# A change to a kernel

A Trainium2 kernel in raw Bass. Each change is traced through the code before it is run; then its result is given, and at the end why.

## The inputs

From the reference program:

~~~python
kernel_name = 'mk_gnn_preln_d1_gnn_r8_425aab'
_drawn_inputs = setup_inputs
def setup_inputs(seed: int=0):
    np.random.seed(seed)
    _w = jnp.asarray
    def _rec_inputs():
        import jax
        import jax.numpy as jnp
        _gk = jax.random.key(seed)
        x = -0.000202 + 1 * jax.random.normal(jax.random.fold_in(_gk, 1), (12500, 128), jnp.float32)
        _s = jax.random.randint(jax.random.fold_in(_gk, 2), (100000,), 0, 12500, jnp.int32)
        _d = jax.random.randint(jax.random.fold_in(_gk, 3), (100000,), 0, 12500, jnp.int32)
        _loop = jnp.arange(12500, dtype=jnp.int32)
        src = jnp.concatenate([_s, _d, _loop])
        dst = jnp.concatenate([_d, _s, _loop])
        _o = jnp.argsort(dst, stable=True)
        src = src[_o]
        dst = dst[_o]
        edge_attr_16 = 0.000254156 + 0.999948 * jax.random.normal(jax.random.fold_in(_gk, 11), (212500, 16), jnp.float32)
        return (x, src, dst, edge_attr_16)
    x, src, dst, edge_attr_16 = _rec_inputs()
    def _L0_gnn_setup():
        import jax, jax.numpy as jnp
        import numpy as np
        N, E = (6250, 100000)
        D, ED, L = (128, 16, 3)
        key = jax.random.key(seed)
        ks = jax.random.split(key, 16)
        inp = {'x': jax.random.normal(ks[0], (N, D), jnp.float32), 'edge_index': jax.random.randint(ks[1], (2, E), 0, N, jnp.int64), 'edge_attr': jax.random.normal(ks[2], (E, ED), jnp.float32), 'enc_w': jax.random.normal(ks[3], (D, D), jnp.float32) / np.sqrt(D), 'enc_b': jnp.zeros((D,), jnp.float32), 'edge_w': jax.random.normal(ks[4], (L, ED, D), jnp.float32) / np.sqrt(ED), 'edge_b': jnp.zeros((L, D), jnp.float32), 'mlp_w1': jax.random.normal(ks[5], (L, D, 2 * D), jnp.float32) / np.sqrt(D), 'mlp_b1': jnp.zeros((L, 2 * D), jnp.float32), 'mlp_w2': jax.random.normal(ks[6], (L, 2 * D, D), jnp.float32) / np.sqrt(2 * D), 'mlp_b2': jnp.zeros((L, D), jnp.float32), 'eps': jnp.zeros((L,), jnp.float32), 'out_w': jax.random.normal(ks[7], (D * (L + 1), D), jnp.float32) / np.sqrt(D * (L + 1)), 'out_b': jnp.zeros((D,), jnp.float32)}
        return inp
    _L0_gnn_all = _L0_gnn_setup()
    _L0_gnn_in = {k: v for k, v in _L0_gnn_all.items() if k in ('enc_w', 'enc_b', 'edge_w', 'edge_b', 'mlp_w1', 'mlp_b1', 'mlp_w2', 'mlp_b2', 'eps', 'out_w', 'out_b')}
    del _L0_gnn_all
    return {'x': x, 'src': src, 'dst': dst, 'edge_attr_16': edge_attr_16, 'L0_gnn_enc_w': _L0_gnn_in['enc_w'], 'L0_gnn_enc_b': _L0_gnn_in['enc_b'], 'L0_gnn_edge_w': _L0_gnn_in['edge_w'], 'L0_gnn_edge_b': _L0_gnn_in['edge_b'], 'L0_gnn_mlp_w1': _L0_gnn_in['mlp_w1'], 'L0_gnn_mlp_b1': _L0_gnn_in['mlp_b1'], 'L0_gnn_mlp_w2': _L0_gnn_in['mlp_w2'], 'L0_gnn_mlp_b2': _L0_gnn_in['mlp_b2'], 'L0_gnn_eps': _L0_gnn_in['eps'], 'L0_gnn_out_w': _L0_gnn_in['out_w'], 'L0_gnn_out_b': _L0_gnn_in['out_b']}
def setup_inputs(seed=0):
    import zlib
    import numpy as np
    out = dict(_drawn_inputs(seed))
    spreads = {'L0_gnn_enc_b': (0.0, 0.1),
     'L0_gnn_edge_b': (0.0, 0.1),
     'L0_gnn_mlp_b1': (0.0, 0.1),
     'L0_gnn_mlp_b2': (0.0, 0.1),
     'L0_gnn_eps': (0.0, 0.1),
     'L0_gnn_out_b': (0.0, 0.1)}
    factors = {}
    for name, (base, spread) in spreads.items():
        noise = np.random.default_rng([zlib.crc32(name.encode()), seed]).standard_normal(out[name].shape)
        drawn = base * np.exp(spread * noise) if base else spread * noise
        out[name] = jnp.asarray(drawn.astype(out[name].dtype))
    for name, factor in factors.items():
        out[name] = (out[name] * factor).astype(out[name].dtype)
    return out
~~~

## The kernel

This version passes the check below. Parts that the changes do not touch are left out, as marked.

~~~python
import concourse.bass as bass
from concourse import mybir
from contextlib import ExitStack
P = 128
D = 128
KE = 16
WIN = 64
TG = 4
HB = 8
RING = 16
UT = 4
UC = UT * P
XP = 20
NE_PS = 3
NA_PS = 2
NHOT = 4
S0 = 32
N0 = 4
def gnn_kernel(nc, x_t, src_t, dst_t, dst_g, ea_t, enc_w, enc_b, edge_w, edge_b, w1, b1, w2, b2,
               eps, out_w, out_b, out, edges):
    f32, i32 = mybir.dt.float32, mybir.dt.int32
    ALU, ACT, AX = mybir.AluOpType, mybir.ActivationFunctionType, mybir.AxisListType
    NT = x_t.shape[1] // D
    NP = NT * P
    NI = NT // UT
    NTE = src_t.shape[1]
    NG = NTE // TG
    NB = NG // HB
    NBODY = NG // RING
    SPARE = NTE - -(-edges // P)
    L = w1.shape[0]
    HC = w1.shape[2] // D
    GR = 4
    KA = TG * KE + 1
    NPARTS = NT // XP
    assert NT % XP == 0 and XP % UT == 0 and NG % (2 * RING) == 0 and NG <= P * GR and HC == 2 and NI > 8
    assert SPARE < RING * TG and NI <= NB
    h_table = [nc.dram_tensor(f"h_table{u}", (NP, D), f32).ap() for u in range(2)]
    h_rows = [h.rearrange("(t p) d -> p t d", p=P) for h in h_table]
    spans_dram = nc.dram_tensor("spans", (2, NG), i32).ap()
    ctx = ExitStack()
    with ctx:
        def sb(name, shape, dt=f32):
            return ctx.enter_context(nc.sbuf_tensor(name, shape, dt))
        def sem(name):
            return ctx.enter_context(nc.semaphore(name))
        def sems(name, n):
            return [sem(f"{name}{i}") for i in range(n)]
        out_acc = sb("out_acc", [P, NT, D])
        agg_t = sb("agg_t", [P, NP + WIN])
        rows = sb("rows", [P, RING, TG, D])
# ... lines 52 to 57 left out
        spans_i = sb("spans_i", [NG // GR, 2, GR], i32)
        base_row = sb("base_row", [1, NG], i32)
        far_row = sb("far_row", [1, NG], i32)
        span_row = sb("span_row", [1, NG], i32)
        span_max = sb("span_max", [1, 1], i32)
        later_lo = [sb(f"later_lo{i}", [1, 2 * NB]) for i in range(2)]
        ends_i = sb("ends_i", [1, NI], i32)
        ends = sb("ends", [1, NI])
        block_i = sb("block_i", [1, NB], i32)
        block_f = sb("block_f", [1, NB])
# ... lines 68 to 71 left out
        iota_i = sb("iota_i", [P, WIN], i32)
        iota = sb("iota", [P, WIN])
        iota_far = sb("iota_far", [P, WIN])
        ident = sb("ident", [P, P])
        encw = sb("encw", [P, D])
        encb = sb("encb", [P, 1])
# ... lines 78 to 82 left out
        outw = sb("outw", [P, L + 1, D])
        outb = sb("outb", [P, D])
        eps1 = sb("eps1", [P, L + 1])
        lneps = sb("lneps", [P, 1])
        first_root = sb("first_root", [P, 1])
        mean = sb("mean", [P, NT])
        dif = sb("dif", [P, NT])
        var = sb("var", [P, NT])
        vs = sb("vs", [P, NT])
        std = sb("std", [P, NT])
        rstd = sb("rstd", [P, NT])
        nmr = sb("nmr", [P, NT])
        hid = sb("hid", [P, HC, UC])
        h_t = sb("h_t", [P, UC])
        h_n = sb("h_n", [P, UT, D])
        p_hn = [rows[:, u, :, :] for u in range(2)]
        p_turned = [rows[:, 2 + u, :, :].rearrange("p t d -> p (t d)") for u in range(2)]
        p_ht = [rows[:, 4 + u, :, :].rearrange("p t d -> p (t d)") for u in range(2)]
        p_rows = [rows[:, 6 + u, :, :] for u in range(2)]
        early = rows[:, 8:12, :, :].rearrange("p r t d -> p (r t d)")
        dst_n = early[0:NG // GR, :].bitcast(i32).rearrange("c (g e) -> c g e", g=GR)
        below = early[0:1, 0:NB * NI].rearrange("a (b i) -> a b i", i=NI)
        dst_i = rows[:, 12:16, :, :].rearrange("p r t d -> p (r t d)")[:, 0:NTE].bitcast(i32)
        hot_flat = onehot[:, :, :, :].rearrange("p r t w -> p (r t w)")
        base_all = hot_flat[:, 0:NG].bitcast(i32)
        stats = hot_flat[:, NG:NG + 6 * NT].rearrange("p (t s) -> p t s", s=6)
        bank = [ctx.enter_context(nc.psum_tensor(f"bank{i}", [P, 512], f32)) for i in range(8)]
        e_ps = bank[0:NE_PS]
        agg_ps = bank[NE_PS:NE_PS + NA_PS]
        iota_ps = bank[5][:, 0:WIN]
        zh_ps, zt_ps = bank[6], bank[7]
        turn_ps, enc_ps, back_ps = bank[0:2], bank[2:4], bank[4:6]
        s_par = sem("s_par")
        s_enc = sem("s_enc")
        s_edgew = sem("s_edgew")
# ... lines 118 to 120 left out
        s_span = sem("s_span")
        s_sp_out = sem("s_sp_out")
        s_sp_in = sem("s_sp_in")
# ... lines 124 to 128 left out
        s_stats = sem("s_stats")
        s_var = sem("s_var")
        s_std = sem("s_std")
        s_norm = sem("s_norm")
        p_norm_a = sem("p_norm_a")
        p_norm_g = sem("p_norm_g")
        p_turn = sem("p_turn")
        p_moved = sem("p_moved")
        p_enc = sem("p_enc")
        p_h = sem("p_h")
        p_kept = sem("p_kept")
        p_back = sem("p_back")
        p_copied = sem("p_copied")
        outb_added = sem("outb_added")
        o0_done = sem("o0_done")
        o0_added = sem("o0_added")
        seeded0 = sem("seeded0")
# ... lines 146 to 152 left out
        seeded = sem("seeded")
        o_added = sem("o_added")
        stored = sem("stored")
        p_stored = sems("p_stored", 2)
        s_w = sem("s_w")
        idx_in = sems("idx_in", 4)
        attr_in = sems("attr_in", 2)
        gathered = sems("gathered", RING)
        e_done = sem("e_done")
# ... lines 162 to 169 left out
        s_out = sem("s_out")
        s_passed = {eng.engine: sem(f"s_passed_{name}") for name, eng in (
            ("pool", nc.gpsimd), ("act", nc.scalar), ("pe", nc.tensor), ("dve", nc.vector))}
        N_PAR = 5
        N_CONST = 10
        block = ctx.enter_context(nc.Block())
        def take(eng, s, n):
            eng.wait_ge(s, n)
            eng.sem_clear(s)
        def wait_apart(eng, s, n):
            eng.wait_ge(s, n)
            eng.sem_inc(s_passed[eng.engine], 1)
        def load_extra(eng):
            eng.wait_ge(s_ready, 1)
            return eng.value_load(extra[0:1, 0:1], min_val=0, max_val=NP // WIN + 1)
        def far_passes(eng, n, one_pass, after=None):
            with eng.If(n > 0):
                with eng.Fori(0, n):
# ... lines 188 to 190 left out
        def load_unit(eng, hb):
            return eng.value_load(unit_at[0:1, bass.ds(hb, 1)], min_val=0, max_val=NI)
        def unit_before(unit):
            return nc.s_assert_within(unit - 1, 0, NI - 1, skip_runtime_bounds_check_because=(
                "the table holds 1 to NI or 0, and 0 is branched around"))
        def load_left(eng):
            return eng.value_load(unit_at[0:1, NB:NB + 1], min_val=0, max_val=NI)
        def nodes_left(eng, first, node_body):
            with eng.If(first < NI):
                with eng.Fori(first, NI) as i:
                    node_body(i)
        @block.sync
        def _(sp):
            def load_x(part):
                t = slice(part * XP, (part + 1) * XP)
                sp.dma_start(out_acc[:, t, :], x_t[:, t.start * D:t.stop * D].rearrange("p (t d) -> p t d", d=D))\
                  .then_inc(s_x[part], 16)
            for part in range(NPARTS):
                load_x(part)
                if part == 1:
                    sp.dma_start(dst_n, dst_g.rearrange("c (g e) -> c g e", g=GR)).then_inc(s_dst, 16)
            sp.dma_start(dst_i, dst_t).then_inc(s_dst_t, 16)
            sp.wait_ge(s_zeroed, 3)
            for j in range(TG):
                cols = slice(j * D, (j + 1) * D)
                sp.dma_start(edgew[j * KE:(j + 1) * KE, :, cols], edge_w.rearrange("l k n -> k l n"))\
                  .then_inc(s_edgew, 16)
                sp.dma_start(edgew[KA - 1:KA, :, cols], edge_b.rearrange("(a l) n -> a l n", a=1))\
                  .then_inc(s_edgew, 16)
            for i in range(NI):
                sp.wait_ge(p_copied, i + 1)
                sp.dma_start(h_rows[0][:, i * UT:(i + 1) * UT, :], p_rows[i % 2]).then_inc(p_stored[i % 2], 16)
            with sp.Fori(0, L) as l:
                def far_pass():
                    with sp.Fori(0, NG) as g:
                        take(sp, f_next, 1)
                        sp.dma_start(idx[0][:, 0:TG], src_t[:, bass.ds(g * TG, TG)]).then_inc(f_idx, 16)
                        sp.dma_start(attr[0][0:KA - 1, 0:P], ea_t[:, bass.ds(g * P, P)]).then_inc(f_attr, 16)
                with sp.Fori(0, NB // 4) as c:
                    for r in range(4):
                        b = c * 4 + r
                        m = l * NB + b
                        sp.wait_ge(summed, m * HB + (S0 - 3 * HB))
                        sp.dma_start(idx[r][:, :], src_t[:, bass.ds(b * (HB * TG), HB * TG)])\
                          .then_inc(idx_in[r], 16)
                        sp.wait_ge(e_done, m * HB + (S0 - HB))
                        sp.dma_start(attr[r % 2][0:KA - 1, :], ea_t[:, bass.ds(b * (HB * P), HB * P)])\
                          .then_inc(attr_in[r % 2], 16)
                far_passes(sp, load_extra(sp), far_pass)
            with sp.Fori(0, NI) as i:
                sp.wait_ge(o_added, i + ((L - 1) * NI + 1 + N0))
                sp.dma_start(out[:, bass.ds(i * (UT * D), UT * D)].rearrange("p (t d) -> p t d", d=D),
                             out_acc[:, bass.ds(i * UT, UT), :]).then_inc(s_out, 16)
            sp.wait_ge(s_out, 16 * NI)
        @block.gpsimd
        def _(g):
# ... lines 247 to 252 left out
            g.memset(lneps[:, :], 1e-5).then_inc(s_const, 1)
            g.memset(agg_t[:, NP:NP + WIN], 0.0).then_inc(s_const, 1)
            for i in range(2):
                g.memset(later_lo[i][:, NB:2 * NB], float(2 * NP)).then_inc(s_const, 1)
# ... lines 257 to 260 left out
            for i in range(2):
                g.memset(attr[i][:, :], 1.0).then_inc(s_zeroed, 1)
            for i in range(NI):
                if i % (XP // UT) == 0:
                    g.wait_ge(s_norm, i // (XP // UT) + 1)
                if i >= 2:
                    g.wait_ge(p_turn, i - 1)
                for j in range(1, UT):
                    t = i * UT + j
                    last = g.tensor_scalar(p_hn[i % 2][:, j, :], out_acc[:, t, :], rstd[:, t:t + 1], nmr[:, t:t + 1],
                                           ALU.mult, ALU.add)
                last.then_inc(p_norm_g, 1)
            def gather(l, dst, index):
                return g.indirect_dma_start(dst, None, h_table[l % 2], bass.IndirectOffsetOnAxis(ap=index, axis=0))
            for u in range(2):
                g.wait_ge(p_stored[u], (NI + 1 - u) // 2 * 16)
            for l in range(L):
                if l:
                    g.wait_ge(stored, l * NI * 16 + 16)
                def far_pass():
                    with g.Fori(0, NG):
                        take(g, f_idx, 16)
                        for j in range(TG):
                            gather(l, rows[:, 0, j, :], idx[0][:, j:j + 1]).then_inc(f_rows, 16)
                        g.wait_ge(f_rows, 16 * TG)
                        g.inc_swdge_sem([f_rows], [16 * TG], mode="sub")
                        g.sem_inc(f_got, 1)
# ... lines 288 to 300 left out
                                    g.inc_swdge_sem([gathered[slot]], [16], mode="add")
# ... lines 302 to 306 left out
        def _(act):
            for s in (hid_ready, h_ready):
                act.sem_inc(s, N0)
            act.dma_start(encw[:, :], enc_w).then_inc(s_enc, 16)
            act.dma_start(encb[:, :], enc_b).then_inc(s_enc, 16)
            act.dma_start(b1s[:, :], b1).then_inc(s_par, 16)
            act.dma_start(b2s[:, :], b2).then_inc(s_par, 16)
            act.dma_start(eps1[:, 0:L], eps.partition_broadcast(P)).then_inc(s_par, 16)
            act.dma_start(outw[:, :, :], out_w.rearrange("(l k) n -> k l n", k=D)).then_inc(s_par, 16)
            act.dma_start(outb[:, :], out_b.partition_broadcast(P)).then_inc(s_par, 16)
            act.wait_ge(s_const, N_CONST)
            nc.scalar.activation(first_root[:, :], lneps[:, :], ACT.Sqrt, bias=lneps[:, 0:1])
            def roots(part):
                t = slice(part * XP, (part + 1) * XP)
                act.wait_ge(s_var, part + 1)
                nc.scalar.activation(std[:, t], var[:, t], ACT.Sqrt, bias=lneps[:, 0:1]).then_inc(s_std, 1)
            def normalise(i):
                if i % (XP // UT) == 0:
                    act.wait_ge(s_norm, i // (XP // UT) + 1)
                if i >= 2:
                    act.wait_ge(p_turn, i - 1)
                for j in range(1):
                    t = i * UT + j
                    last = nc.scalar.activation(p_hn[i % 2][:, j, :], out_acc[:, t, :], ACT.Relu,
                                                bias=nmr[:, t:t + 1], scale=rstd[:, t:t + 1])
                last.then_inc(p_norm_a, 1)
            def take_h0(i):
                if i == 0:
                    act.wait_ge(s_enc, 32)
                act.wait_ge(p_enc, i + 1)
                if i >= 2:
                    act.wait_ge(p_back, i - 1)
                nc.scalar.activation(p_ht[i % 2], enc_ps[i % 2][:, :], ACT.Identity, bias=encb[:, 0:1])\
                  .then_inc(p_h, 1)
                nc.scalar.activation(agg_t[:, i * UC:(i + 1) * UC], enc_ps[i % 2][:, :], ACT.Identity,
                                     bias=encb[:, 0:1]).then_inc(p_kept, 1)
            roots(0)
            normalise(0)
            for i in range(NI):
                if i + 1 < NI:
                    normalise(i + 1)
                if i >= 1:
                    take_h0(i - 1)
                if i % (XP // UT) == 1 and i // (XP // UT) + 1 < NPARTS:
                    roots(i // (XP // UT) + 1)
            take_h0(NI - 1)
            act.wait_ge(s_span, 1)
            for i in range(2):
                act.dma_start(spans_dram[i, :].rearrange("(c g) -> c g", g=GR), spans_i[:, i, :])\
                   .then_inc(s_sp_out, 16)
            act.wait_ge(s_sp_out, 32)
            act.dma_start(base_row[:, :], spans_dram[0:1, :]).then_inc(s_sp_in, 16)
            act.dma_start(far_row[:, :], spans_dram[0:1, :]).then_inc(s_sp_in, 16)
            act.dma_start(span_row[:, :], spans_dram[1:2, :]).then_inc(s_sp_in, 16)
            act.dma_start(base_all, spans_dram[0, :].partition_broadcast(P)).then_inc(s_sp_in, 16)
            act.wait_ge(s_eps, 1)
            for i in range(NI):
                act.wait_ge(o0_done, i + 1)
                cols = agg_t[:, i * UC:(i + 1) * UC]
                nc.scalar.activation(cols, cols, ACT.Identity, scale=eps1[:, 0:1]).then_inc(seeded0, 1)
            def far_pass():
                with act.Fori(0, NG):
                    take(act, f_sum, 1)
                    nc.scalar.activation(rows[:, 0, :, :], rows[:, 0, :, :], ACT.Relu).then_inc(f_msg, 1)
            n_far = load_extra(act)
            def load_weights(l):
                act.dma_start(w1s[:, :], w1[l, :, :]).then_inc(s_w, 16)
                act.dma_start(w2s[:, :, :], w2[l, :, :].rearrange("(c p) n -> p c n", p=D))\
                   .then_inc(s_w, 16)
# ... lines 376 to 395 left out
                def node_body(i):
                    relu_z(i)
                    relu_h(i)
                    store(i)
# ... lines 400 to 414 left out
        def _(pe):
# ... lines 416 to 420 left out
            def turn(i):
                pe.wait_ge(p_norm_a, i + 1)
                pe.wait_ge(p_norm_g, i + 1)
                if i >= 2:
                    pe.wait_ge(p_moved, i - 1)
                for j in range(UT):
                    last = nc.tensor.transpose(turn_ps[i % 2][:, j * P:(j + 1) * P], p_hn[i % 2][:, j, :], ident[:, :])
                last.then_inc(p_turn, 1)
            def encode(i):
                if i == 0:
                    pe.wait_ge(s_enc, 32)
                pe.wait_ge(p_moved, i + 1)
                if i >= 2:
                    pe.wait_ge(p_kept, i - 1)
                nc.tensor.matmul(enc_ps[i % 2][:, :], encw[:, :], p_turned[i % 2], start=True, stop=True)\
                  .then_inc(p_enc, 1)
            def turn_back(i):
                pe.wait_ge(p_h, i + 1)
                if i >= 2:
                    pe.wait_ge(p_copied, i - 1)
                for j in range(UT):
                    last = nc.tensor.transpose(back_ps[i % 2][:, j * P:(j + 1) * P], p_ht[i % 2][:, j * P:(j + 1) * P],
                                               ident[:, :])
                last.then_inc(p_back, 1)
            turn(0)
            for i in range(NI):
                if i + 1 < NI:
                    turn(i + 1)
                encode(i)
                if i >= 1:
                    turn_back(i - 1)
            turn_back(NI - 1)
            for i in range(NI):
                if i == 0:
                    pe.wait_ge(s_par, 16 * N_PAR)
                    pe.wait_ge(p_kept, NI)
                    pe.wait_ge(p_copied, NI)
                if i >= 8:
                    pe.wait_ge(o0_added, i - 7)
                for j in range(UT):
                    cols = slice((i * UT + j) * P, (i * UT + j + 1) * P)
                    last = nc.tensor.matmul(bank[i % 8][:, j * D:(j + 1) * D], agg_t[:, cols], outw[:, 0, :],
                                            start=True, stop=True)
                last.then_inc(o0_done, 1)
            pe.wait_ge(o0_added, NI)
            pe.wait_ge(s_edgew, 32 * TG)
            def edge_terms(dst, cols, l):
                return nc.tensor.matmul(dst[:, :], cols, edgew[:, bass.ds(l, 1), :].rearrange("p a n -> p (a n)"),
                                        start=True, stop=True)
            def window_sums(dst, slot, hot_slot):
                for j in range(TG):
                    last = nc.tensor.matmul(dst[:, 0:WIN], rows[:, slot, j, :], onehot[:, hot_slot, j, :],
                                            start=(j == 0), stop=(j == TG - 1))
                return last
            n_far = load_extra(pe)
            with pe.Fori(0, L) as l:
                def far_pass():
                    with pe.Fori(0, NG):
                        take(pe, f_attr, 16)
                        edge_terms(e_ps[0], attr[0][:, 0:P], l).then_inc(f_e, 1)
                        take(pe, f_hot, 1)
                        take(pe, f_msg, 1)
                        window_sums(agg_ps[0], 0, 0).then_inc(f_agg, 1)
# ... lines 484 to 508 left out
                def node_body(i):
                    node_z(i)
                    node_h(i)
                    node_out(i)
# ... lines 513 to 549 left out
        def _(dve):
# ... lines 551 to 556 left out
            def own(ins):
                step[0] += 1
                ins.then_inc(s_step, 1)
                dve.wait_ge(s_step, step[0])
            dve.wait_ge(s_const, N_CONST)
            own(v.tensor_copy(iota[:, :], iota_i[:, :]))
            own(v.tensor_copy(iota_far[:, :], iota[:, :]))
            own(v.tensor_copy(ends[:, :], ends_i[:, :]))
            own(v.tensor_copy(block_f[:, :], block_i[:, :]))
            def tile_stats(part, first, n):
                if first == 0:
                    dve.wait_ge(s_x[part], 16)
                for t in range(part * XP + first, part * XP + first + n):
                    v.bn_stats(stats[:, t, :], out_acc[:, t, :]).then_inc(s_stats, 1)
            def variance(part):
                t = slice(part * XP, (part + 1) * XP)
                dve.wait_ge(s_stats, (part + 1) * XP)
                own(v.tensor_tensor(dif[:, t], stats[:, t, 1], stats[:, t, 4], ALU.subtract))
                own(v.tensor_tensor(dif[:, t], dif[:, t], dif[:, t], ALU.mult))
                own(v.tensor_tensor(vs[:, t], stats[:, t, 2], stats[:, t, 5], ALU.add))
                own(v.tensor_scalar(vs[:, t], vs[:, t], 1.0 / D, None, ALU.mult))
                v.scalar_tensor_tensor(out=var[:, t], in0=dif[:, t], scalar=0.25, in1=vs[:, t], op0=ALU.mult,
                                       op1=ALU.add).then_inc(s_var, 1)
                own(v.tensor_tensor(mean[:, t], stats[:, t, 1], stats[:, t, 4], ALU.add))
            def scale_and_shift(part):
                t = slice(part * XP, (part + 1) * XP)
                dve.wait_ge(s_std, part + 1)
                own(v.reciprocal(rstd[:, t], std[:, t]))
                v.scalar_tensor_tensor(out=nmr[:, t], in0=mean[:, t], scalar=-0.5, in1=rstd[:, t], op0=ALU.mult,
                                       op1=ALU.mult).then_inc(s_norm, 1)
            def move_turned(i):
                dve.wait_ge(p_turn, i + 1)
                if i >= 2:
                    dve.wait_ge(p_enc, i - 1)
                v.tensor_scalar(p_turned[i % 2], turn_ps[i % 2][:, :], 0.0, None, ALU.max).then_inc(p_moved, 1)
            def copy_rows(i):
                dve.wait_ge(p_back, i + 1)
                if i >= 2:
                    dve.wait_ge(p_stored[i % 2], i // 2 * 16)
                v.tensor_copy(p_rows[i % 2], back_ps[i % 2][:, :].rearrange("p (t d) -> p t d", d=D))\
                 .then_inc(p_copied, 1)
            def find_spans():
                dve.wait_ge(s_dst, 16)
                own(v.tensor_reduce(lo[:, 0, :], dst_n, AX.X, ALU.min))
                own(v.tensor_reduce(lo[:, 1, :], dst_n, AX.X, ALU.max))
                own(v.tensor_tensor(span[:, :], lo[:, 1, :], lo[:, 0, :], ALU.subtract))
                own(v.tensor_copy(spans_i[:, 0, :], lo[:, 0, :]))
                v.tensor_copy(spans_i[:, 1, :], span[:, :]).then_inc(s_span, 1)
            def find_units():
                dve.wait_ge(s_sp_in, 64)
                dve.wait_ge(s_dst_t, 16)
                own(v.tensor_reduce(span_max[:, :], span_row[:, :], AX.X, ALU.max))
# ... lines 609 to 640 left out
                                    dst_i.rearrange("p (g t) -> p g t", t=TG),
                                    base_all.unsqueeze(2).broadcast_to([P, NG, TG]), ALU.subtract))
                dve.sem_inc(s_ready, 1)
            U = XP // UT
            tile_stats(0, 0, XP)
            variance(0)
            scale_and_shift(0)
            move_turned(0)
            for i in range(NI):
                part, u = i // U, i % U
                if part + 1 < NPARTS and u < 2:
                    tile_stats(part + 1, u * (XP // 2), XP // 2)
                if i + 1 < NI:
                    move_turned(i + 1)
                if part + 1 < NPARTS and u == 1:
                    variance(part + 1)
                if i >= 1:
                    copy_rows(i - 1)
                if part + 1 < NPARTS and u == 2:
                    scale_and_shift(part + 1)
            copy_rows(NI - 1)
            find_spans()
            dve.wait_ge(s_par, 16 * N_PAR)
            own(v.tensor_scalar(eps1[:, :], eps1[:, :], 1.0, None, ALU.add))
            dve.sem_inc(s_eps, 1)
            for i in range(NI):
                if i == 8:
                    find_units()
                dve.wait_ge(o0_done, i + 1)
                acc = out_acc[:, i * UT:(i + 1) * UT, :]
                v.tensor_tensor(acc, bank[i % 8][:, :].rearrange("p (t d) -> p t d", d=D), acc, ALU.add)\
                 .then_inc(o0_added, 1)
                dve.wait_ge(o0_added, i + 1)
                v.tensor_tensor(acc, acc, outb[:, :].unsqueeze(1).broadcast_to([P, UT, D]), ALU.add)\
                 .then_inc(outb_added, 1)
            dve.wait_ge(outb_added, NI)
            def one_hot(slot, numbers, g):
                return v.tensor_tensor(onehot[:, slot, :, :], numbers.unsqueeze(1).broadcast_to([P, TG, WIN]),
                                       dst_rel[:, bass.ds(g * TG, TG)].unsqueeze(2).broadcast_to([P, TG, WIN]),
                                       ALU.is_equal)
            def load_base(table, g):
                return dve.value_load(table[0:1, bass.ds(g, 1)], min_val=0, max_val=NP)
            def add_window(base, ps):
                cols = agg_t[:, bass.ds(base, WIN)]
                return v.tensor_tensor(cols, ps[:, 0:WIN], cols, ALU.add)
            def add_terms(slot, ps):
                part = rows[:, slot, :, :]
                return v.tensor_tensor(part, ps[:, :].rearrange("p (t d) -> p t d", d=D), part, ALU.add)
            def far_pass():
                v.tensor_scalar(iota_far[:, :], iota_far[:, :], float(WIN), None, ALU.add).then_inc(f_shift, 1)
                v.tensor_scalar(far_row[:, :], far_row[:, :], float(WIN), float(NP), ALU.add, ALU.min)\
                 .then_inc(f_shift, 1)
                take(dve, f_shift, 2)
                with dve.Fori(0, NG) as g:
                    dve.sem_inc(f_next, 1)
                    one_hot(0, iota_far[:, :], g).then_inc(f_hot, 1)
                    take(dve, f_e, 1)
                    take(dve, f_got, 1)
                    add_terms(0, e_ps[0]).then_inc(f_sum, 1)
                    base = load_base(far_row, g)
                    take(dve, f_agg, 1)
                    add_window(base, agg_ps[0]).then_inc(f_add, 1)
                    take(dve, f_add, 1)
# ... lines 704 to 755 left out
    rows = -(-n // (P * tiles_up_to)) * P * tiles_up_to
# ... lines 757 to 759 left out
def kernel(x, src, dst, edge_attr_16, L0_gnn_enc_w, L0_gnn_enc_b, L0_gnn_edge_w, L0_gnn_edge_b, L0_gnn_mlp_w1,
# ... lines 761 to 790 left out
    args = {k: nc.dram_tensor(k, a.shape, mybir.dt.from_np(a.dtype), kind="ExternalInput").ap()
            for k, a in arrays.items()}
    args["out"] = nc.dram_tensor("out", arrays["x_t"].shape, mybir.dt.float32, kind="ExternalOutput").ap()
# ... lines 794 to 798 left out
~~~

## The check

Each version is built for the chip and then run in the instruction-level simulator with its race detector on. The run must end, and the outputs must be finite and agree with the reference within bounds. A version can fail by a data race, a semaphore race, a deadlock, NaN or inf, wrong values, a read of memory that it has not written, or a refusal by the build. The simulator fills memory that was never written with NaN and refuses most reads of bytes that still belong to an earlier tile. The race detector takes semaphore waits and drains, with what follows from them, as order. Queue order serves between TensorE's matmuls and transposes, except in the row-tile case below; on another engine it does not order a compute instruction's write after an earlier compute instruction's read, whatever the distance. It also counts as data races, when nothing orders them, two engines on one PSUM bank and 32-partition quadrant, reads included; two matmuls from different row tiles of one tiling mode into one bank and quadrant; and two Pool instructions in which different Q7 cores both read or both write the same 16 partitions, the cores being counted from each operand's start partition. A wait on an engine's compute instruction covers its earlier compute instructions. Most reads of SBUF or PSUM bytes last written under another tensor's name are refused, padding included.

## Change 1, to the kernel above

~~~diff
--- before.py
+++ after.py
@@ -11,6 +11,7 @@
 UT = 4
 UC = UT * P
 XP = 20
+FIRST = 8
 NE_PS = 3
 NA_PS = 2
 NHOT = 4
@@ -32,8 +33,9 @@
     HC = w1.shape[2] // D
     GR = 4
     KA = TG * KE + 1
-    NPARTS = NT // XP
-    assert NT % XP == 0 and XP % UT == 0 and NG % (2 * RING) == 0 and NG <= P * GR and HC == 2 and NI > 8
+    parts = [0, FIRST] + list(range(XP, NT + 1, XP))
+    NPARTS = len(parts) - 1
+    assert NT % XP == 0 and FIRST % UT == 0 and FIRST < XP and XP % UT == 0 and NG % (2 * RING) == 0 and NG <= P * GR and HC == 2 and NI > 8
     assert SPARE < RING * TG and NI <= NB
     h_table = [nc.dram_tensor(f"h_table{u}", (NP, D), f32).ap() for u in range(2)]
     h_rows = [h.rearrange("(t p) d -> p t d", p=P) for h in h_table]
@@ -83,6 +85,7 @@
         outw = sb("outw", [P, L + 1, D])
         outb = sb("outb", [P, D])
         eps1 = sb("eps1", [P, L + 1])
+        encb1 = sb("encb1", [P, 1])
         lneps = sb("lneps", [P, 1])
         first_root = sb("first_root", [P, 1])
         mean = sb("mean", [P, NT])
@@ -95,10 +98,9 @@
         hid = sb("hid", [P, HC, UC])
         h_t = sb("h_t", [P, UC])
         h_n = sb("h_n", [P, UT, D])
-        p_hn = [rows[:, u, :, :] for u in range(2)]
-        p_turned = [rows[:, 2 + u, :, :].rearrange("p t d -> p (t d)") for u in range(2)]
-        p_ht = [rows[:, 4 + u, :, :].rearrange("p t d -> p (t d)") for u in range(2)]
-        p_rows = [rows[:, 6 + u, :, :] for u in range(2)]
+        p_hn = [rows[:, u, :, :] for u in range(4)]
+        p_rows = [rows[:, 4 + u, :, :] for u in range(4)]
+        encb_row = h_t[:, 0:D]
         early = rows[:, 8:12, :, :].rearrange("p r t d -> p (r t d)")
         dst_n = early[0:NG // GR, :].bitcast(i32).rearrange("c (g e) -> c g e", g=GR)
         below = early[0:1, 0:NB * NI].rearrange("a (b i) -> a b i", i=NI)
@@ -111,7 +113,9 @@
         agg_ps = bank[NE_PS:NE_PS + NA_PS]
         iota_ps = bank[5][:, 0:WIN]
         zh_ps, zt_ps = bank[6], bank[7]
-        turn_ps, enc_ps, back_ps = bank[0:2], bank[2:4], bank[4:6]
+        turn_ps, enc_ps, h_ps = bank[0:2], bank[2:4], bank[4:6]
+        o0_ps = [bank[i] for i in (6, 7, 0, 1)]
+        outb_ps = bank[4]
         s_par = sem("s_par")
         s_enc = sem("s_enc")
         s_edgew = sem("s_edgew")
@@ -133,12 +137,11 @@
         p_norm_a = sem("p_norm_a")
         p_norm_g = sem("p_norm_g")
         p_turn = sem("p_turn")
-        p_moved = sem("p_moved")
-        p_enc = sem("p_enc")
+        p_kept = sem("p_kept")
         p_h = sem("p_h")
-        p_kept = sem("p_kept")
-        p_back = sem("p_back")
-        p_copied = sem("p_copied")
+        p_biased = sem("p_biased")
+        h0_enc = sem("h0_enc")
+        h0_ready = sem("h0_ready")
         outb_added = sem("outb_added")
         o0_done = sem("o0_done")
         o0_added = sem("o0_added")
@@ -153,7 +156,7 @@
         seeded = sem("seeded")
         o_added = sem("o_added")
         stored = sem("stored")
-        p_stored = sems("p_stored", 2)
+        p_stored = sems("p_stored", 4)
         s_w = sem("s_w")
         idx_in = sems("idx_in", 4)
         attr_in = sems("attr_in", 2)
@@ -170,7 +173,7 @@
         s_out = sem("s_out")
         s_passed = {eng.engine: sem(f"s_passed_{name}") for name, eng in (
             ("pool", nc.gpsimd), ("act", nc.scalar), ("pe", nc.tensor), ("dve", nc.vector))}
-        N_PAR = 5
+        N_PAR = 6
         N_CONST = 10
         block = ctx.enter_context(nc.Block())
         def take(eng, s, n):
@@ -179,6 +182,8 @@
         def wait_apart(eng, s, n):
             eng.wait_ge(s, n)
             eng.sem_inc(s_passed[eng.engine], 1)
+        def part_ahead(i):
+            return (i + 7) // (XP // UT) + 1, (i + 7) % (XP // UT)
         def load_extra(eng):
             eng.wait_ge(s_ready, 1)
             return eng.value_load(extra[0:1, 0:1], min_val=0, max_val=NP // WIN + 1)
@@ -202,12 +207,12 @@
         @block.sync
         def _(sp):
             def load_x(part):
-                t = slice(part * XP, (part + 1) * XP)
+                t = slice(parts[part], parts[part + 1])
                 sp.dma_start(out_acc[:, t, :], x_t[:, t.start * D:t.stop * D].rearrange("p (t d) -> p t d", d=D))\
                   .then_inc(s_x[part], 16)
             for part in range(NPARTS):
                 load_x(part)
-                if part == 1:
+                if part == 2:
                     sp.dma_start(dst_n, dst_g.rearrange("c (g e) -> c g e", g=GR)).then_inc(s_dst, 16)
             sp.dma_start(dst_i, dst_t).then_inc(s_dst_t, 16)
             sp.wait_ge(s_zeroed, 3)
@@ -218,8 +223,8 @@
                 sp.dma_start(edgew[KA - 1:KA, :, cols], edge_b.rearrange("(a l) n -> a l n", a=1))\
                   .then_inc(s_edgew, 16)
             for i in range(NI):
-                sp.wait_ge(p_copied, i + 1)
-                sp.dma_start(h_rows[0][:, i * UT:(i + 1) * UT, :], p_rows[i % 2]).then_inc(p_stored[i % 2], 16)
+                sp.wait_ge(p_biased, i + 1)
+                sp.dma_start(h_rows[0][:, i * UT:(i + 1) * UT, :], p_rows[i % 4]).then_inc(p_stored[i % 4], 16)
             with sp.Fori(0, L) as l:
                 def far_pass():
                     with sp.Fori(0, NG) as g:
@@ -261,19 +266,19 @@
             for i in range(2):
                 g.memset(attr[i][:, :], 1.0).then_inc(s_zeroed, 1)
             for i in range(NI):
-                if i % (XP // UT) == 0:
-                    g.wait_ge(s_norm, i // (XP // UT) + 1)
-                if i >= 2:
-                    g.wait_ge(p_turn, i - 1)
+                if i * UT in parts:
+                    g.wait_ge(s_norm, parts.index(i * UT) + 1)
+                if i >= 4:
+                    g.wait_ge(p_turn, i - 3)
                 for j in range(1, UT):
                     t = i * UT + j
-                    last = g.tensor_scalar(p_hn[i % 2][:, j, :], out_acc[:, t, :], rstd[:, t:t + 1], nmr[:, t:t + 1],
+                    last = g.tensor_scalar(p_hn[i % 4][:, j, :], out_acc[:, t, :], rstd[:, t:t + 1], nmr[:, t:t + 1],
                                            ALU.mult, ALU.add)
                 last.then_inc(p_norm_g, 1)
             def gather(l, dst, index):
                 return g.indirect_dma_start(dst, None, h_table[l % 2], bass.IndirectOffsetOnAxis(ap=index, axis=0))
-            for u in range(2):
-                g.wait_ge(p_stored[u], (NI + 1 - u) // 2 * 16)
+            for u in range(4):
+                g.wait_ge(p_stored[u], (NI + 3 - u) // 4 * 16)
             for l in range(L):
                 if l:
                     g.wait_ge(stored, l * NI * 16 + 16)
@@ -308,7 +313,8 @@
             for s in (hid_ready, h_ready):
                 act.sem_inc(s, N0)
             act.dma_start(encw[:, :], enc_w).then_inc(s_enc, 16)
-            act.dma_start(encb[:, :], enc_b).then_inc(s_enc, 16)
+            act.dma_start(encb_row, enc_b.rearrange("d a -> (a d)").partition_broadcast(P)).then_inc(s_enc, 16)
+            act.dma_start(encb[:, :], enc_b).then_inc(s_par, 16)
             act.dma_start(b1s[:, :], b1).then_inc(s_par, 16)
             act.dma_start(b2s[:, :], b2).then_inc(s_par, 16)
             act.dma_start(eps1[:, 0:L], eps.partition_broadcast(P)).then_inc(s_par, 16)
@@ -317,53 +323,53 @@
             act.wait_ge(s_const, N_CONST)
             nc.scalar.activation(first_root[:, :], lneps[:, :], ACT.Sqrt, bias=lneps[:, 0:1])
             def roots(part):
-                t = slice(part * XP, (part + 1) * XP)
+                t = slice(parts[part], parts[part + 1])
                 act.wait_ge(s_var, part + 1)
-                nc.scalar.activation(std[:, t], var[:, t], ACT.Sqrt, bias=lneps[:, 0:1]).then_inc(s_std, 1)
+                nc.scalar.activation(std[:, t], var[:, t], ACT.Sqrt, bias=lneps[:, 0:1], scale=1.0 / D)\
+                  .then_inc(s_std, 1)
             def normalise(i):
-                if i % (XP // UT) == 0:
-                    act.wait_ge(s_norm, i // (XP // UT) + 1)
-                if i >= 2:
-                    act.wait_ge(p_turn, i - 1)
-                for j in range(1):
-                    t = i * UT + j
-                    last = nc.scalar.activation(p_hn[i % 2][:, j, :], out_acc[:, t, :], ACT.Relu,
-                                                bias=nmr[:, t:t + 1], scale=rstd[:, t:t + 1])
-                last.then_inc(p_norm_a, 1)
-            def take_h0(i):
-                if i == 0:
-                    act.wait_ge(s_enc, 32)
-                act.wait_ge(p_enc, i + 1)
-                if i >= 2:
-                    act.wait_ge(p_back, i - 1)
-                nc.scalar.activation(p_ht[i % 2], enc_ps[i % 2][:, :], ACT.Identity, bias=encb[:, 0:1])\
-                  .then_inc(p_h, 1)
-                nc.scalar.activation(agg_t[:, i * UC:(i + 1) * UC], enc_ps[i % 2][:, :], ACT.Identity,
-                                     bias=encb[:, 0:1]).then_inc(p_kept, 1)
+                if i * UT in parts:
+                    act.wait_ge(s_norm, parts.index(i * UT) + 1)
+                if i >= 4:
+                    act.wait_ge(p_turn, i - 3)
+                t = i * UT
+                nc.scalar.activation(p_hn[i % 4][:, 0, :], out_acc[:, t, :], ACT.Relu, bias=nmr[:, t:t + 1],
+                                     scale=rstd[:, t:t + 1]).then_inc(p_norm_a, 1)
+            def keep_turned(i):
+                act.wait_ge(p_turn, i + 1)
+                nc.scalar.activation(agg_t[:, i * UC:(i + 1) * UC], turn_ps[i % 2][:, :], ACT.Relu)\
+                  .then_inc(p_kept, 1)
             roots(0)
             normalise(0)
+            normalise(1)
+            roots(1)
             for i in range(NI):
-                if i + 1 < NI:
-                    normalise(i + 1)
-                if i >= 1:
-                    take_h0(i - 1)
-                if i % (XP // UT) == 1 and i // (XP // UT) + 1 < NPARTS:
-                    roots(i // (XP // UT) + 1)
-            take_h0(NI - 1)
-            act.wait_ge(s_span, 1)
-            for i in range(2):
-                act.dma_start(spans_dram[i, :].rearrange("(c g) -> c g", g=GR), spans_i[:, i, :])\
-                   .then_inc(s_sp_out, 16)
-            act.wait_ge(s_sp_out, 32)
-            act.dma_start(base_row[:, :], spans_dram[0:1, :]).then_inc(s_sp_in, 16)
-            act.dma_start(far_row[:, :], spans_dram[0:1, :]).then_inc(s_sp_in, 16)
-            act.dma_start(span_row[:, :], spans_dram[1:2, :]).then_inc(s_sp_in, 16)
-            act.dma_start(base_all, spans_dram[0, :].partition_broadcast(P)).then_inc(s_sp_in, 16)
+                keep_turned(i)
+                part, u = part_ahead(i)
+                if part < NPARTS and u == 4:
+                    roots(part)
+                if i + 2 < NI:
+                    normalise(i + 2)
             act.wait_ge(s_eps, 1)
             for i in range(NI):
-                act.wait_ge(o0_done, i + 1)
-                cols = agg_t[:, i * UC:(i + 1) * UC]
-                nc.scalar.activation(cols, cols, ACT.Identity, scale=eps1[:, 0:1]).then_inc(seeded0, 1)
+                if i == 2:
+                    act.wait_ge(s_span, 1)
+                    for u in range(2):
+                        act.dma_start(spans_dram[u, :].rearrange("(c g) -> c g", g=GR), spans_i[:, u, :])\
+                           .then_inc(s_sp_out, 16)
+                if i == 4:
+                    act.wait_ge(s_sp_out, 32)
+                    act.dma_start(base_row[:, :], spans_dram[0:1, :]).then_inc(s_sp_in, 16)
+                    act.dma_start(far_row[:, :], spans_dram[0:1, :]).then_inc(s_sp_in, 16)
+                    act.dma_start(span_row[:, :], spans_dram[1:2, :]).then_inc(s_sp_in, 16)
+                    act.dma_start(base_all, spans_dram[0, :].partition_broadcast(P)).then_inc(s_sp_in, 16)
+                act.wait_ge(h0_enc, i + 1)
+                if i >= 2:
+                    act.wait_ge(o0_done, i - 1)
+                nc.scalar.activation(hid[:, i % 2, :], enc_ps[i % 2][:, :], ACT.Identity, bias=encb[:, 0:1])\
+                  .then_inc(h0_ready, 1)
+                nc.scalar.activation(agg_t[:, i * UC:(i + 1) * UC], enc_ps[i % 2][:, :], ACT.Identity,
+                                     bias=encb1[:, 0:1], scale=eps1[:, 0:1]).then_inc(seeded0, 1)
             def far_pass():
                 with act.Fori(0, NG):
                     take(act, f_sum, 1)
@@ -422,46 +428,45 @@
                 pe.wait_ge(p_norm_a, i + 1)
                 pe.wait_ge(p_norm_g, i + 1)
                 if i >= 2:
-                    pe.wait_ge(p_moved, i - 1)
+                    pe.wait_ge(p_kept, i - 1)
                 for j in range(UT):
-                    last = nc.tensor.transpose(turn_ps[i % 2][:, j * P:(j + 1) * P], p_hn[i % 2][:, j, :], ident[:, :])
+                    last = nc.tensor.transpose(turn_ps[i % 2][:, j * P:(j + 1) * P], p_hn[i % 4][:, j, :], ident[:, :])
                 last.then_inc(p_turn, 1)
-            def encode(i):
-                if i == 0:
-                    pe.wait_ge(s_enc, 32)
-                pe.wait_ge(p_moved, i + 1)
+            def h0_rows(i):
+                pe.wait_ge(p_kept, i + 1)
                 if i >= 2:
-                    pe.wait_ge(p_kept, i - 1)
-                nc.tensor.matmul(enc_ps[i % 2][:, :], encw[:, :], p_turned[i % 2], start=True, stop=True)\
-                  .then_inc(p_enc, 1)
-            def turn_back(i):
-                pe.wait_ge(p_h, i + 1)
+                    pe.wait_ge(p_biased, i - 1)
+                for j in range(UT):
+                    cols = slice((i * UT + j) * P, (i * UT + j + 1) * P)
+                    last = nc.tensor.matmul(h_ps[i % 2][:, j * D:(j + 1) * D], agg_t[:, cols], encw[:, :],
+                                            start=True, stop=True)
+                last.then_inc(p_h, 1)
+            def h0_turned(i):
                 if i >= 2:
-                    pe.wait_ge(p_copied, i - 1)
+                    pe.wait_ge(seeded0, i - 1)
+                nc.tensor.matmul(enc_ps[i % 2][:, :], encw[:, :], agg_t[:, i * UC:(i + 1) * UC], start=True, stop=True)\
+                  .then_inc(h0_enc, 1)
+            def o0(i):
+                pe.wait_ge(h0_ready, i + 1)
+                if i >= 4:
+                    pe.wait_ge(o0_added, i - 3)
                 for j in range(UT):
-                    last = nc.tensor.transpose(back_ps[i % 2][:, j * P:(j + 1) * P], p_ht[i % 2][:, j * P:(j + 1) * P],
-                                               ident[:, :])
-                last.then_inc(p_back, 1)
+                    last = nc.tensor.matmul(o0_ps[i % 4][:, j * D:(j + 1) * D], hid[:, i % 2, j * P:(j + 1) * P],
+                                            outw[:, 0, :], start=True, stop=True)
+                last.then_inc(o0_done, 1)
             turn(0)
+            pe.wait_ge(s_enc, 32)
             for i in range(NI):
                 if i + 1 < NI:
                     turn(i + 1)
-                encode(i)
-                if i >= 1:
-                    turn_back(i - 1)
-            turn_back(NI - 1)
+                h0_rows(i)
+            pe.wait_ge(p_kept, NI)
+            pe.wait_ge(s_par, 16 * N_PAR)
+            h0_turned(0)
             for i in range(NI):
-                if i == 0:
-                    pe.wait_ge(s_par, 16 * N_PAR)
-                    pe.wait_ge(p_kept, NI)
-                    pe.wait_ge(p_copied, NI)
-                if i >= 8:
-                    pe.wait_ge(o0_added, i - 7)
-                for j in range(UT):
-                    cols = slice((i * UT + j) * P, (i * UT + j + 1) * P)
-                    last = nc.tensor.matmul(bank[i % 8][:, j * D:(j + 1) * D], agg_t[:, cols], outw[:, 0, :],
-                                            start=True, stop=True)
-                last.then_inc(o0_done, 1)
+                if i + 1 < NI:
+                    h0_turned(i + 1)
+                o0(i)
             pe.wait_ge(o0_added, NI)
             pe.wait_ge(s_edgew, 32 * TG)
             def edge_terms(dst, cols, l):
@@ -559,42 +564,34 @@
                 ins.then_inc(s_step, 1)
                 dve.wait_ge(s_step, step[0])
             dve.wait_ge(s_const, N_CONST)
-            own(v.tensor_copy(iota[:, :], iota_i[:, :]))
-            own(v.tensor_copy(iota_far[:, :], iota[:, :]))
-            own(v.tensor_copy(ends[:, :], ends_i[:, :]))
-            own(v.tensor_copy(block_f[:, :], block_i[:, :]))
             def tile_stats(part, first, n):
                 if first == 0:
                     dve.wait_ge(s_x[part], 16)
-                for t in range(part * XP + first, part * XP + first + n):
+                for t in range(parts[part] + first, parts[part] + first + n):
                     v.bn_stats(stats[:, t, :], out_acc[:, t, :]).then_inc(s_stats, 1)
             def variance(part):
-                t = slice(part * XP, (part + 1) * XP)
-                dve.wait_ge(s_stats, (part + 1) * XP)
+                t = slice(parts[part], parts[part + 1])
+                dve.wait_ge(s_stats, parts[part + 1])
                 own(v.tensor_tensor(dif[:, t], stats[:, t, 1], stats[:, t, 4], ALU.subtract))
-                own(v.tensor_tensor(dif[:, t], dif[:, t], dif[:, t], ALU.mult))
+                own(v.scalar_tensor_tensor(out=dif[:, t], in0=dif[:, t], scalar=0.25 * D, in1=dif[:, t], op0=ALU.mult,
+                                           op1=ALU.mult))
                 own(v.tensor_tensor(vs[:, t], stats[:, t, 2], stats[:, t, 5], ALU.add))
-                own(v.tensor_scalar(vs[:, t], vs[:, t], 1.0 / D, None, ALU.mult))
-                v.scalar_tensor_tensor(out=var[:, t], in0=dif[:, t], scalar=0.25, in1=vs[:, t], op0=ALU.mult,
-                                       op1=ALU.add).then_inc(s_var, 1)
+                v.tensor_tensor(var[:, t], dif[:, t], vs[:, t], ALU.add).then_inc(s_var, 1)
                 own(v.tensor_tensor(mean[:, t], stats[:, t, 1], stats[:, t, 4], ALU.add))
             def scale_and_shift(part):
-                t = slice(part * XP, (part + 1) * XP)
+                t = slice(parts[part], parts[part + 1])
                 dve.wait_ge(s_std, part + 1)
                 own(v.reciprocal(rstd[:, t], std[:, t]))
                 v.scalar_tensor_tensor(out=nmr[:, t], in0=mean[:, t], scalar=-0.5, in1=rstd[:, t], op0=ALU.mult,
                                        op1=ALU.mult).then_inc(s_norm, 1)
-            def move_turned(i):
-                dve.wait_ge(p_turn, i + 1)
-                if i >= 2:
-                    dve.wait_ge(p_enc, i - 1)
-                v.tensor_scalar(p_turned[i % 2], turn_ps[i % 2][:, :], 0.0, None, ALU.max).then_inc(p_moved, 1)
-            def copy_rows(i):
-                dve.wait_ge(p_back, i + 1)
-                if i >= 2:
-                    dve.wait_ge(p_stored[i % 2], i // 2 * 16)
-                v.tensor_copy(p_rows[i % 2], back_ps[i % 2][:, :].rearrange("p (t d) -> p t d", d=D))\
-                 .then_inc(p_copied, 1)
+            def bias_rows(i):
+                dve.wait_ge(p_h, i + 1)
+                if i == 0:
+                    dve.wait_ge(s_enc, 32)
+                if i >= 4:
+                    dve.wait_ge(p_stored[i % 4], i // 4 * 16)
+                v.tensor_tensor(p_rows[i % 4], h_ps[i % 2][:, :].rearrange("p (t d) -> p t d", d=D),
+                                encb_row.unsqueeze(1).broadcast_to([P, UT, D]), ALU.add).then_inc(p_biased, 1)
             def find_spans():
                 dve.wait_ge(s_dst, 16)
                 own(v.tensor_reduce(lo[:, 0, :], dst_n, AX.X, ALU.min))
@@ -641,37 +638,46 @@
                                     dst_i.rearrange("p (g t) -> p g t", t=TG),
                                     base_all.unsqueeze(2).broadcast_to([P, NG, TG]), ALU.subtract))
                 dve.sem_inc(s_ready, 1)
-            U = XP // UT
-            tile_stats(0, 0, XP)
+            tile_stats(0, 0, FIRST)
             variance(0)
+            tile_stats(1, 0, 4)
             scale_and_shift(0)
-            move_turned(0)
+            tile_stats(1, 4, XP - FIRST - 4)
+            variance(1)
+            tile_stats(2, 0, 5)
+            scale_and_shift(1)
+            tile_stats(2, 5, 5)
             for i in range(NI):
-                part, u = i // U, i % U
-                if part + 1 < NPARTS and u < 2:
-                    tile_stats(part + 1, u * (XP // 2), XP // 2)
-                if i + 1 < NI:
-                    move_turned(i + 1)
-                if part + 1 < NPARTS and u == 1:
-                    variance(part + 1)
-                if i >= 1:
-                    copy_rows(i - 1)
-                if part + 1 < NPARTS and u == 2:
-                    scale_and_shift(part + 1)
-            copy_rows(NI - 1)
+                bias_rows(i)
+                part, u = part_ahead(i)
+                if part == 2 and u < 4:
+                    tile_stats(2, 10 if u == 2 else 14, 4 if u == 2 else 6)
+                elif part < NPARTS and u < 4:
+                    tile_stats(part, u * (XP // 4), XP // 4)
+                if part < NPARTS and u == 3:
+                    variance(part)
+                if part < NPARTS and u == 4:
+                    scale_and_shift(part)
             find_spans()
+            own(v.tensor_copy(iota[:, :], iota_i[:, :]))
+            own(v.tensor_copy(iota_far[:, :], iota[:, :]))
+            own(v.tensor_copy(ends[:, :], ends_i[:, :]))
+            own(v.tensor_copy(block_f[:, :], block_i[:, :]))
             dve.wait_ge(s_par, 16 * N_PAR)
             own(v.tensor_scalar(eps1[:, :], eps1[:, :], 1.0, None, ALU.add))
+            own(v.tensor_tensor(encb1[:, :], encb[:, :], eps1[:, 0:1], ALU.mult))
             dve.sem_inc(s_eps, 1)
+            own(v.tensor_copy(outb_ps.rearrange("p (t d) -> p t d", d=D),
+                              outb[:, :].unsqueeze(1).broadcast_to([P, UT, D])))
             for i in range(NI):
-                if i == 8:
+                if i == 6:
                     find_units()
                 dve.wait_ge(o0_done, i + 1)
                 acc = out_acc[:, i * UT:(i + 1) * UT, :]
-                v.tensor_tensor(acc, bank[i % 8][:, :].rearrange("p (t d) -> p t d", d=D), acc, ALU.add)\
+                v.tensor_tensor(acc, o0_ps[i % 4][:, :].rearrange("p (t d) -> p t d", d=D), acc, ALU.add)\
                  .then_inc(o0_added, 1)
                 dve.wait_ge(o0_added, i + 1)
-                v.tensor_tensor(acc, acc, outb[:, :].unsqueeze(1).broadcast_to([P, UT, D]), ALU.add)\
+                v.tensor_tensor(acc, outb_ps.rearrange("p (t d) -> p t d", d=D), acc, ALU.add)\
                  .then_inc(outb_added, 1)
             dve.wait_ge(outb_added, NI)
             def one_hot(slot, numbers, g):
~~~

### Trace

1. Hunks in order.
- `FIRST = 8`; `parts`, `NPARTS` redefined: x parts, `s_x`, `s_var`, `s_std`, `s_norm` counts.
- New `encb1` [P,1]; `p_hn` = rows slots 0-3, `p_rows` = slots 4-7; `encb_row` aliases `h_t[:, 0:D]`.
- Banks: turn 0-1, enc 2-3, `h_ps` 4-5, `o0_ps` 6,7,0,1, `outb_ps` bank 4.
- Semaphores renamed; `p_stored` has 4; `N_PAR = 6`; `part_ahead`.
- SP: part slices; stores wait on `p_biased`, ring of 4.
- Pool: `s_norm` wait by `parts`, `p_turn` at i-3, final `p_stored` counts.
- ACT: DMA of `encb_row`; `roots` scale 1/D; `keep_turned` into `agg_t`; span DMAs moved into the second loop; `hid`, `agg_t` written from `enc_ps`.
- PE: `turn`, `h0_rows`, `h0_turned`, `o0`.
- DVE: stats schedule, variance algebra, `bias_rows`, iota copies moved, `encb1`, `outb_ps`.

2. Numbers. 12500 nodes need 98 tiles; `NT % 20 == 0` gives NT = 100, NI = 25. parts = [0,8,20,40,60,80,100], NPARTS = 6. The allocation of `s_x` is left out, as are the bodies of the node and edge functions and most of `find_units`; nothing is inferred from them. `s_par` DMAs: encb, b1s, b2s, eps1, outw, outb = 6, matching `N_PAR`. `s_enc`: encw and `encb_row` = 32.

3. Stats schedule. `part_ahead`: i=0→(2,2), 1→(2,3), 2→(2,4), 3-7→part 3, 8-12→4, 13-17→5, 18→6. Part 2 tiles: offsets 0-4, 5-9, 10-13, 14-19, complete; `s_stats` is 40 at `variance(2)`. Parts 3-5: four groups of 5, with `s_x` waited at first == 0.

4. Deadlock in phase one? Part 2: DVE `bias_rows(1)` needs `p_h` 2, so `p_kept` 2; then `variance(2)` gives `s_var` 3. ACT at i=2: `keep_turned(2)`, `roots(2)`. PE's `h0_rows(1)` sits after `turn(2)`, needing `normalise(2)` (ACT i=0, tile 8, `s_norm` 2 from the prologue). `scale_and_shift(2)` follows `bias_rows(2)`, which needs `h0_rows(2)`, after `turn(3)`, tile 12, part 1. The first use of `s_norm` 3 is `normalise(5)` (tile 20) at ACT i=3. Part 3 ends at i=7: `h0_rows(7)` follows `turn(8)`, tile 32, part 2; `normalise(10)` is issued at ACT i=8. Every wait points backwards; no cycle.

5. Rings of phase one. `p_hn[i%4]` rewritten after `p_turn >= i-3`, i.e. turn(i-4) finished. `turn_ps[i%2]`: `p_kept >= i-1` covers `keep_turned(i-2)`. `h_ps[i%2]`: `p_biased >= i-1`. `p_rows[i%4]`: i=4 waits `p_stored[0]` 16; i=24 waits 96. Could a later store fill that count? Store i needs `p_biased` i+1, so one store per slot is in flight. Pool's final counts: u=0: 28//4 = 7, others 6; stores per slot 7,6,6,6. These agree.

6. Arithmetic. `var` = 0.25·D·dif² + vs, scaled by 1/D in the Sqrt: the old variance. `keep_turned` applies Relu, as `max 0` did. `h0_rows`: lhsT `agg_t[:, cols]` [feature, node], rhs `encw` gives [node, n], plus `encb_row`. Seed: eps1·enc + encb·eps1 = (1+eps)·h0. Values match.

7. Phase two, PE and ACT. `h0_turned(i)` reads `agg_t` block i; ACT overwrites it after `h0_enc >= i+1`, a wait on a later TensorE matmul that also covers `h0_rows(i)`. `enc_ps[i%2]` is reused after `seeded0 >= i-1`, the second of ACT's two reads. `hid[:, i%2]` waits `o0_done >= i-1`. Banks 0,1 in `o0(2)`, `o0(3)` follow `pe.wait_ge(p_kept, NI)`. `o0_ps[i%4]` waits `o0_added >= i-3`. `encb`, `encb1` reach ACT through `s_eps`, raised after `own(...)` waits. Each DVE add takes a single PSUM input, which the Trainium skill page "PSUM — Partial Sum Buffer" requires.

8. `out_acc` update against its readers: `o0_done` follows all turns, which waited `p_norm_a`/`p_norm_g` 25; `bn_stats` are covered by `s_stats` waits. Ordered.

9. `outb_ps` in bank 4. The copy follows `bias_rows(24)`, which read `h_ps[0]` = bank 4. Is write-after-read ordered on DVE? `find_spans` and later `own` waits are on later DVE instructions and cover it. PE's last write to bank 4 is `h0_rows(24)`, covered by `p_h` 25. An fp32 DVE write to PSUM is legal.

10. Later reuse of bank 4. `agg_ps = bank[3:5]`, so `agg_ps[1]` is bank 4. DVE's last read is the `outb_added` add for i=24, issued after `o0_added` reaches 25; PE waits only `o0_added >= NI`. Is there another chain? Messages in `rows` need `add_terms` on DVE, and `one_hot` on DVE, both after `dve.wait_ge(outb_added, NI)`; `window_sums` reads `onehot` and `rows`, so its waits, left out, must follow those DVE instructions. No printed line opens a race here.

11. `base_all` and `stats` in `hot_flat`: columns 0:NG and NG onward, disjoint. `below` and `dst_n` share `early`; `find_spans` precedes `find_units` with `own` waits. `find_units` at DVE i=6 needs `s_sp_in` 64, issued at ACT i=4, which needs only `s_span`, `o0_done` 2 and `h0_enc` 4. `h0_turned(3)` precedes `o0(2)`. It completes; `ends`, `block_f` copies precede it.

12. Bank 1 and `e_ps`/bank 3: ACT's last reads of `enc_ps[0]` (bank 2, i=24) are the `hid` write (`h0_ready` 25) and then the seed (`seeded0` 25). PE's chain: `o0(24)` waits `h0_ready >= 25`, covering only the first activation. `e_ps[2]` is bank 2; `agg_ps[0]` is bank 3. Seed 23 (bank 3) precedes `h0_ready` 25 and is covered. Seed 24 reads bank 2. PE then waits `o0_added >= 25`, `s_edgew`, `s_ready`: `o0_added` 25 derives from `o0_done` 25, from `h0_ready` 25; `s_ready` is raised in `find_units` at i=6. None covers seed 24.

13. Follow it. `edge_terms` reads `attr` and `edgew` and writes an `e_ps` bank; it needs `attr_in` and a free bank. With three banks the first three groups go to banks 0,1,2 before any `add_terms` has to free one. `attr_in` comes from SP after the stores and waits `summed`/`e_done` at S0 offsets (m=0: 8 and 24, below S0 = 32), with no tie to ACT's seed. In the old code `seeded0` activations touched SBUF only and `o0_added >= NI` freed all eight banks; the new code adds a PSUM reader whose last access that wait misses. `e_terms` is left out and the diff does not touch it; any `seeded0` wait there had no printed purpose on PE, since `agg_t` windows are added by DVE. PE writing bank 2 is thus unordered with ACT reading it, which the detector counts regardless of timing.

14. `encb_row` in `h_t`: the DMA writes under the name `h_t`; the last read is `bias_rows(24)`, ahead of `s_eps`, which ACT waits on before any later `h_t` write. Closed.

15. Weighing. Counts, values and phase one close. The open item is bank 2: seed 24 on ACT against the third edge matmul on PE, with no printed wait between them. A wait inside the omitted edge code could close it, so the forecast carries doubt, but on the printed lines a PSUM data race is expected.

Verdict before the run: it fails with a data race (chance of passing: 36 in 100).

### Result

The version failed with a data race.

~~~text
PsumBankConflict: PSUM bank conflict (core 0): PE WRITE(bank2) and the earlier Activation READ(bank2) both use PSUM bank 2, partitions 0-31, and nothing orders them: the earlier instruction is Activation instruction #121 and engine PE is only synchronized with Activation instructions through #120.
Prior Instruction I-3733 : ACT Activation out=[dt.float32@agg_t_set+12288:[[12864, 128], [1, 512]]] in=[dt.float32@bank2_set:[[512, 128], [1, 512]], dt.float32@encb1_set:[[1, 128], [1, 1]], dt.float32@eps1_set:[[4, 128], [1, 1]], 0] func=ActivationFunctionType.Identity  update:S[seeded0]++1
Current Instruction I-5156 :  PE Matmult out=[dt.float32@bank2_set:[[512, 128], [1, 512]]] in=[dt.float32@edgew_set:R[PE_tmp_5129][[1536, 65], [1, 512]], dt.float32@attr0_set+256:[[1024, 65], [1, 128]]] start_tensor_calc=True stop_tensor_calc=True tile_size=(128, 128) tile_position=(0, 0)  update:S[e_done]++1
~~~

## Trying a fix

Steps 12 and 13 found this fault: Activation #121 is seed 24 (`agg_t_set+12288` is 24*512), reading bank2; PE's `attr0_set+256` matmul is the third group. PE is synchronized through #120, `hid`'s write behind `h0_ready` 25. PE must await `seeded0` NI before any edge matmul.

~~~diff
--- before.py
+++ after.py
@@ -469,4 +469,5 @@
                 o0(i)
             pe.wait_ge(o0_added, NI)
+            pe.wait_ge(seeded0, NI)
             pe.wait_ge(s_edgew, 32 * TG)
             def edge_terms(dst, cols, l):
~~~

ACT raises `seeded0` once per unit, so NI covers both readers of each `enc_ps` bank. Seed 24 needs only `h0_enc` 25 and `o0_done` 23, both raised earlier in PE's queue, so the wait cannot deadlock. A left-out clear of `seeded0` could upset it. The `outb_ps` reads of bank 4 appear covered by the later `one_hot` dependence. A second fault in the left-out node or edge code is the main remaining risk. Chance of passing: 85 in 100.

The patched version passed the check.

The run confirms that the added wait clears the reported conflict and that nothing hidden behind it failed; the patched version was not run on a chip. The patch cures the fault. It gives up any overlap of seed 24 with PE's later work. The forecast's "needs only" is false: ACT also waits on `s_eps`, `s_span` and `s_sp_out`, none of which depends on the new wait. Its remarks on a clear of `seeded0` and on bank 4 rested on left-out lines.

## Why change 1 failed

The deciding rule comes from the message and the check: a wait on an engine's compute instruction covers that instruction and its earlier compute instructions, not a later one, and two engines on one bank and quadrant need an order. Before the change, `pe.wait_ge(p_kept, NI)` covered ACT's `enc_ps` reads, and the `seeded0` activation touched SBUF only. A chip would be harmed when the two overlap (not run): the Trainium skill page "PSUM — Partial Sum Buffer" states that such an overlap raises `PSUM_COLLISION` and that colliding readers mostly get wrong data, here in the last block of `agg_t`.

The trace in hindsight. Steps 12 and 13 decided it. Step 12's heading names bank 1, which its text does not treat; the text rightly follows bank 2, `enc_ps[0]`. Step 13's claim that "the first three groups go to banks 0,1,2", and its reading that the omitted edge code (it says `e_terms`, a name that is not printed) held no `seeded0` wait, rested on left-out lines; the message bears out both for bank 2. Step 10 closed the bank 4 reuse on the unseen waits around `window_sums`. The patched version keeps those lines, and the simulator found no race there. Step 11's "needs only" omits ACT's waits on `s_eps` and `s_sp_out`; neither depends on `find_units`, so its conclusion stands. Step 2 took NT = 100 with the padding code left out; the message's `agg_t` row of 12864 elements, NP + WIN, bears it out. Its "nothing is inferred from them" is false: steps 10 and 13 infer from the left-out edge code.

To carry over. When a change gives a PSUM bank a new reader just before a phase that reuses the bank, find that engine's last read of it and check that the next writer on another engine waits, directly or through a chain of waits, on that read or on a later compute instruction or explicit drain of the reading engine, not only on one before it.
